# A change to a kernel

A Trainium2 kernel in raw Bass. Each change is traced through the code before it is run; then its result is given, and at the end why.

## The inputs

From the reference program:

~~~python
kernel_name = 'mk_seq_postln_d1_jaxref_r2_e5f0d8'
~~~

The reference program's inputs, by name, type and shape:

~~~text
L0_attn_x: float32 [2, 4096, 512]
L0_attn_h_filter: float32 [4, 512]
L0_attn_g_filter: float32 [4, 512]
L0_attn_h_synth: float32 [4, 512]
L0_attn_g_synth: float32 [4, 512]
L0_attn_norm_gamma: float32 [512]
L0_attn_norm_beta: float32 [512]
L0_ffn_w_gate: int32 [1536, 512]
L0_ffn_w_up: int32 [1536, 512]
L0_ffn_w_down: int32 [512, 1536]
~~~

## The kernel

This version passes the check below. Parts that the changes do not touch are left out, as marked.

~~~python
from contextlib import ExitStack
import concourse.bass as bass
from concourse import mybir
P = 128
BATCHES, SEQ, C = 2, 4096, 512
HID = 1536
NC = C // P
NH = HID // P
TOK = 1024
PER_BATCH = SEQ // TOK
ITERS = BATCHES * PER_BATCH
BLK = 512
SUBS = TOK // P
DSUB = BLK // P
M1 = TOK // 2
M2 = TOK // 4
XW = TOK + 6
LW = M1 + 2
QW = M2 + 3
HEAD = 32
LN_EPS = 1e-5
ATTN_EPS = 1e-6
X1_SCALE = 2048.0
H_SCALE = 0.125
WSCALE = 1.0 / 127.0
# ... lines 26 to 28 left out
F16 = mybir.dt.float16
# ... lines 30 to 35 left out
NEXT, NOW, ANA, LATE = "next iteration", "this iteration", "analysis", "close of the former analysis"
BESIDE = {
    (0, 0): [(NOW, "xbeta", 4), (NOW, "norm1", 4), (NOW, "norm1q", 4), (LATE, "keys", 0), (NEXT, "bands", 0),
             (NOW, "xbeta", 5)],
    (0, 1): [(NOW, "norm1", 5), (NOW, "norm1q", 5), (NOW, "norm2", 4), (NOW, "normq", 4),
# ... lines 41 to 54 stand in the diff
    (0, 15): [(NEXT, "attend", 1), (NEXT, "synth2", 1)],
    (1, 0): [(NEXT, "synth1b", 0)],
    (1, 1): [(NEXT, "attend", 2), (NEXT, "synth2", 2)],
    (1, 2): [(NEXT, "synth1b", 1)],
    (1, 3): [(NEXT, "attend", 3), (NEXT, "synth2", 3)],
    (1, 5): [(NEXT, "synth1b", 2), (NEXT, "xbeta", 0)],
    (1, 6): [(NEXT, "xbeta", 1)],
    (1, 7): [(NEXT, "synth1b", 3), (NEXT, "xbeta", 2)],
    (1, 8): [(ANA, "band2", 0), (NEXT, "xbeta", 3)],
# ... lines 64 to 75 stand in the diff
        (THEN, "turn", 0), (THEN, "turn", 1), (THIS, "conv1", 3), (THIS, "out1", 3), (THEN, "turn", 2),
        (THEN, "turn", 3), (THIS, "band2", 0), (THIS, "band2", 1), (THIS, "conv2", 2), (THIS, "cast", 0),
        (THEN, "kv", 0), (THIS, "conv2", 3), (THEN, "kv_add", 0), (THIS, "mix", 0), (THIS, "out2", 2), (THIS, "out2", 3),
        (THIS, "exp", 0)]
FIRST_MIX = [("dens", 0), ("h_conv", 2), ("attend", 0), ("h_conv", 3)]
for _c in range(NC):
    FIRST_MIX += [("synth2", _c)] + ([("attend", _c + 1)] if _c + 1 < NC else []) + \
# ... lines 83 to 96 stand in the diff
            return ctx.enter_context(nc.sbuf_tensor(name, shape, dt))
        def sem(name):
            return ctx.enter_context(nc.semaphore(name))
        w16 = sb("w16", [P, PIECES * PW], F16)
        coef = sb("coef", [P, NC, NCOEF])
        gamma_b = sb("gamma_b", [P, C])
        beta_b = sb("beta_b", [P, C])
        edge_sb = sb("edge_sb", [P, 2 * ITERS])
        ident = sb("ident", [P, P])
        mask = sb("mask", [P, P])
# ... lines 107 to 109 left out
        l1 = sb("l1", [P, NC, LW])
        l2 = sb("l2", [P, NC, M2])
        h2 = sb("h2", [P, NC, M2])
        keys = sb("keys", [P, NC, M2])
        kv_sum = sb("kv_sum", [P, NC * P])
# ... lines 115 to 124 stand in the diff
        h1_mem = sb("h1_mem", [P, NC * LW])
# ... lines 126 to 133 stand in the diff
        rs1 = sb("rs1", [P, SUBS, 5])
        rs2 = sb("rs2", [P, SUBS, 6])
        x1_hi = sb("x1_hi", [P, 2, NC, BLK], F16)
        x1_lo = sb("x1_lo", [P, 2, NC, BLK], F16)
        hid = sb("hid", [P, 2 * NH * BLK], F16)
        h_hi = hid[:, 0:NH * BLK].rearrange("p (k n) -> p k n", k=NH)
        h_lo = hid[:, NH * BLK:2 * NH * BLK].rearrange("p (k n) -> p k n", k=NH)
# ... lines 141 to 146 left out
        ps_gu = [[ctx.enter_context(nc.psum_tensor(f"ps_{n}{k}", [P, BLK], F32)) for n in ("gate", "up")]
                 for k in range(2)]
        ps_d = [ctx.enter_context(nc.psum_tensor(f"ps_down{k}", [P, C], F32)) for k in range(2)]
        ps_x = ctx.enter_context(nc.psum_tensor("ps_x", [P, 512], F32))
        ps_y = ctx.enter_context(nc.psum_tensor("ps_y", [P, 512], F32))
        ld_const, zero_pads = sem("ld_const"), sem("zero_pads")
        ld_w = [sem(f"ld_w{n}") for n in range(3)]
        ld_xa = [sem(f"ld_xa{c}") for c in range(NC)]
        ld_xb, ld_q, ld_h2 = sem("ld_xb"), sem("ld_q"), sem("ld_h2")
        ld_xt = [sem(f"ld_xt{n}") for n in range(4)]
        st_q, st_h2 = sem("st_q"), sem("st_h2")
        st_out = [sem(f"st_out{t}") for t in range(DSUB)]
        set_dve, set_pool, coef_ready, w_cast = sem("set_dve"), sem("set_pool"), sem("coef_ready"), sem("w_cast")
        sums_zero = sem("sums_zero")
        l1_first, band2_first, low1_step, band2_step = (sem("l1_first"), sem("band2_first"), sem("low1_step"),
                                                        sem("band2_step"))
        exp_done, keys_step, turned, turn_out = sem("exp_done"), sem("keys_step"), sem("turned"), sem("turn_out")
        kv_ready, kv_added, blocks_step = sem("kv_ready"), sem("kv_added"), sem("blocks_step")
# ... lines 165 to 180 stand in the diff
        var3, rstd3, shift3, out_done = sem("var3"), sem("rstd3"), sem("shift3"), sem("out_done")
        def hold(eng, semaphore, value):
            eng.wait_ge(semaphore, value)
            eng.nop(nofuse=True)
        def before(steps):
            def run(names, index, batch):
                for name, n in names:
                    if name in steps:
                        steps[name](index, batch, n)
# ... lines 190 to 206 left out
        def first(index):
            return isinstance(index, int) and index == 0
        def closed_before(j, batch):
            return batch == 0 or (isinstance(j, int) and j == PER_BATCH)
# ... lines 211 to 232 left out
        def _(sp):
            def load_xa(a, c):
                sp.dma_start(xa[:, c, :], x_chan[:, bass.ds(a, 1), c, :]).then_inc(ld_xa[c], 16)
            def low1(a, batch, p):
# ... lines 237 to 241 left out
            def keys_store(a, batch, _):
                at = (a - PER_BATCH * batch) * M2 + 1
                hold(sp, band2_step, (a + 1) * NC * N_BAND2)
                sp.dma_start(h2_dram[:, batch, :, bass.ds(at, M2)], h2[:, :, :]).then_inc(st_h2, 16)
                hold(sp, keys_step, (a + 1) * N_KEYS)
                sp.dma_start(q_dram[:, batch, :, bass.ds(at, M2)], keys[:, :, :]).then_inc(st_q, 16)
            def load_xb(j):
                sp.dma_start(xb[:, :, :], x_chan[:, bass.ds(j, 1), :, :].rearrange("p a c n -> p (a c) n")
                             ).then_inc(ld_xb, 16)
            def load_bands(j, batch):
                at = (j - PER_BATCH * batch) * M2
                hold(sp, st_q, 16 * PER_BATCH * (batch + 1))
                hold(sp, st_h2, 16 * PER_BATCH * (batch + 1))
                sp.dma_start(q_in[:, :, :], q_dram[:, batch, :, bass.ds(at, QW)]).then_inc(ld_q, 16)
# ... lines 256 to 266 stand in the diff
                for n in range(3):
                    if not first(a):
                        hold(sp, w_cast, 3 * a)
                    sp.dma_start(stage[:, n * PW:(n + 1) * PW], weights[:, bass.ds((a * 3 + n) * PW, PW)]
                                 ).then_inc(ld_w[n], 16)
            def out1(a, batch, c):
                if c == 3:
                    low1(a, batch, 1)
            def first_bands(a, batch, _):
                if isinstance(a, int) and a == PER_BATCH - 1:
                    hold(sp, zero_pads, 64)
                    load_bands(0, 0)
                    for t in range(4):
                        load_xt(0, t)
# ... lines 281 to 293 stand in the diff
                for at, width in ((0, 1), (SEQ // 4 + 1, 2)):
                    sp.dma_start(dram[:, :, :, at:at + width], zeros[:, 0:8 * width].rearrange(
                        "p (b c w) -> p b c w", b=BATCHES, c=NC), allow_slow_non_contiguous=True
# ... lines 297 to 303 stand in the diff
                    for k in range(NH + DSUB):
                        if (b, k) == (0, 0) and more:
                            hold(sp, syn1a_step, N_SYN1A * NC * (i + 1))
                            load_xb(i + 1)
                        beside(b, k, i, batch, analysis, last, steps)
                        if k >= NH:
                            t = k - NH
                            B = 2 * i + b
                            hold(sp, out_done, DSUB * B + t + 1)
                            sp.dma_start(out[bass.ds(B * BLK + t * P, P), :], z[:, t, :]).then_inc(st_out[t], 16)
# ... lines 314 to 317 left out
        def _(pe):
            def turn(a, batch, c):
                bank = (ps_x, ps_y)[c % 2]
                if c == 0:
                    pe.wait_ge(keys_step, (a + 1) * N_KEYS - 1)
                    if batch == 1:
                        pe.wait_ge(s_out, SUBS * (a - PER_BATCH) + 6)
# ... lines 325 to 331 stand in the diff
                    mm = pe.transpose(bank[:, n * P:(n + 1) * P], src, ident[:, :])
                mm.then_inc(turned, 1)
            def kv(a, batch, _):
                pe.wait_ge(turn_out, NC * (a + 1))
                for c in range(NC):
                    for n in range(2):
                        mm = pe.matmul(ps_x[:, c * P:(c + 1) * P], kvt[:, c, n * P:(n + 1) * P],
                                       kvt[:, c, (2 + n) * P:(3 + n) * P], start=(n == 0), stop=(n == 1))
                mm.then_inc(kv_ready, 1)
# ... lines 341 to 365 stand in the diff
                if t == 0:
                    pe.wait_ge(syn1b_step, N_SYN1B * NC * (j + 1))
                    pe.wait_ge(att_done, NC * (j + 1))
                else:
                    pe.wait_ge(s_out, SUBS * j + t)
                if t == 6 and batch == 0:
                    pe.wait_ge(kv_added, j + PER_BATCH + 1)
# ... lines 373 to 397 stand in the diff
                        w = w16[:, (g * NC + c) * PW + k * P:(g * NC + c) * PW + (k + 1) * P]
                        pe.matmul(ps_gu[k % 2][g][:, :], w, x1_hi[:, b, c, :], start=(c == 0), stop=False)
                        mm = pe.matmul(ps_gu[k % 2][g][:, :], w, x1_lo[:, b, c, :], start=False, stop=(c == NC - 1))
                mm.then_inc(gu_ready, 1)
            def down(B, t, chunks):
                if chunks[0] == 0:
                    pe.wait_ge(z_done, DSUB * B + t + 1)
                for k in chunks:
                    if t == 0 and k >= NH - 3:
                        pe.wait_ge(hi_done, NH * B + k + 1)
                        pe.wait_ge(lo_done, NH * B + k + 1)
                    elif t == 0 and k == 0:
                        pe.wait_ge(hi_done, NH * B + NH - 3)
                        pe.wait_ge(lo_done, NH * B + NH - 3)
                    w = w16[:, 2 * NC * PW + k * C:2 * NC * PW + (k + 1) * C]
                    pe.matmul(ps_d[t % 2][:, :], h_hi[:, k, t * P:(t + 1) * P], w, start=(k == 0), stop=False)
                    mm = pe.matmul(ps_d[t % 2][:, :], h_lo[:, k, t * P:(t + 1) * P], w, start=False,
                                   stop=(k == NH - 1))
                if chunks[-1] == NH - 1:
                    mm.then_inc(d_ready, 1)
# ... lines 418 to 427 left out
            def conv1(a, batch, c):
                half = LW // 2
                pe.wait_ge(ld_xa[c], 16 * (a + 1))
                for n in range(2):
                    for k in range(4):
                        at = 2 * n * half + k
                        mm = pe.matmul(ps_gu[c - 2][n][:, 0:half], diag(8 * (c - 2) + k),
                                       xa[:, c, at:at + 2 * half - 1:2], start=(k == 0), stop=(k == 3))
                mm.then_inc(conv1_ready, 1)
            def conv2(a, batch, c):
                pe.wait_ge(low1_step, (2 * a + 2) * N_LOW1)
                for g in range(2):
                    for k in range(4):
                        mm = pe.matmul(ps_d[c - 2][:, g * M2:(g + 1) * M2], diag(8 * (c - 2) + 4 * g + k),
                                       l1[:, c, k:k + 2 * M2 - 1:2], start=(k == 0), stop=(k == 3))
                mm.then_inc(conv2_ready, 1)
            def h_conv(j, batch, c):
                half = LW // 2
                pe.wait_ge(ld_xb, 16)
                pe.wait_ge(l1_first, NC * PER_BATCH + c + 1)
                for n in range(2):
                    for k in range(4):
                        at = 2 * n * half + k
# ... lines 451 to 457 stand in the diff
            run(FIRST_MIX + FIRST_NORM, 0, 0)
            pe.wait_ge(w_cast, PIECES)
            iterations(pe, body)
        @block.scalar
        def _(act):
            def first_tap(dst, src, c, tap, done):
                nc.scalar.activation(dst, src, ACT.Copy, scale=coef[:, c, tap:tap + 1]).then_inc(done, 1)
            def low1(a, batch, p):
# ... lines 466 to 470 left out
            def band2(a, batch, c):
# ... lines 472 to 478 left out
            def exp(a, batch, _):
                act.wait_ge(band2_step, NC * N_BAND2 * (a + 1))
                nc.scalar.activation(keys[:, :, :], keys[:, :, :], ACT.Exp).then_inc(exp_done, 1)
            def turn(a, batch, c):
                act.wait_ge(turned, NC * a + c + 1)
                if c == 0:
                    if batch == 1:
                        act.wait_ge(syn1a_step, N_SYN1A * NC * (a - PER_BATCH + 1))
                    if not first(a):
                        act.wait_ge(kv_ready, a)
                nc.scalar.activation(kvt[:, c, :], (ps_x, ps_y)[c % 2][:, :], ACT.Copy).then_inc(turn_out, 1)
            def high1(j, batch, p):
                if p == 0:
# ... lines 492 to 494 left out
                    if closed_before(j, batch):
                        act.wait_ge(kv_ready, j + PER_BATCH)
                for c in (2 * p, 2 * p + 1):
                    first_tap(h1[:, c, :], xb[:, c, 0:2 * LW - 1:2], c, G0, h1_first)
            def synth2(j, batch, c):
                if c == 0:
                    act.wait_ge(ld_h2, 16 * (j + 1))
                if not (isinstance(j, int) and NC * j + c < 2):
                    act.wait_ge(syn1b_step, N_SYN1B * (NC * j + c - 1))
# ... lines 504 to 514 stand in the diff
            def norm1q(j, batch, t):
                act.wait_ge(nmean1, SUBS * j + t + 1)
                nc.scalar.activation(junk[:, :], x1[:, t, :], ACT.Square, bias=rs1[:, t, 1:2],
                                     accum_out=rs1[:, t, 2:3]).then_inc(s_squares, 1)
            def normq(j, batch, t):
                act.wait_ge(nmean2, SUBS * j + t + 1)
                nc.scalar.activation(junk[:, :], x1[:, t, :], ACT.Square, bias=rs2[:, t, 1:2],
                                     accum_out=rs2[:, t, 2:3]).then_inc(r_squares, 1)
# ... lines 523 to 537 stand in the diff
                act.wait_ge(conv1_ready, 2 * a + c - 1)
                nc.scalar.activation(l1[:, c, 0:half], ps_gu[c - 2][0][:, 0:half], ACT.Copy)
                nc.scalar.activation(l1[:, c, half:LW], ps_gu[c - 2][1][:, 0:half], ACT.Copy
                                     ).then_inc(l1_first, 1)
            def out2(a, batch, c):
                act.wait_ge(conv2_ready, 2 * a + c - 1)
                for g, band in enumerate((l2, h2)):
                    nc.scalar.activation(band[:, c, :], ps_d[c - 2][:, g * M2:(g + 1) * M2], ACT.Copy
                                         ).then_inc(band2_first, 1)
            def cast_weights(a, batch, _):
                if isinstance(a, int) and a == PER_BATCH:
                    return
                for n in range(3):
                    act.wait_ge(ld_w[n], 16 * (a + 1))
                    nc.scalar.activation(w16[:, bass.ds((a * 3 + n) * PW, PW)], stage[:, n * PW:(n + 1) * PW],
                                         ACT.Copy).then_inc(w_cast, 1)
# ... lines 554 to 565 left out
            run = before({**early, **late, "h_out": h_out})
            run(FIRST_MIX + FIRST_NORM, 0, 0)
            def square(B, t):
                act.wait_ge(nmean3, DSUB * B + t + 1)
                nc.scalar.activation(junk[:, :], z[:, t, :], ACT.Square, bias=rs3[:, t, 1:2],
                                     accum_out=rs3[:, t, 2:3]).then_inc(z_squares, 1)
            def normalise(B, t):
                act.wait_ge(shift3, DSUB * B + t + 1)
                nc.scalar.activation(z[:, t, :], z[:, t, :], ACT.Identity, bias=rs3[:, t, 5:6],
                                     scale=rs3[:, t, 4:5]).then_inc(out_done, 1)
            def body(i, batch, analysis, last):
                for b in range(2):
                    B = 2 * i + b
                    for k in range(NH):
                        act.wait_ge(gu_ready, NH * B + k + 1)
                        nc.scalar.activation(gate_s[:, k % 2, :], ps_gu[k % 2][0][:, :], ACT.Silu,
                                             scale=WSCALE / X1_SCALE).then_inc(silu_done, 1)
                        beside(b, k, i, batch, analysis, last, early)
                        act.wait_ge(h_mul, NH * B + k + 3)
                        nc.scalar.activation(h_hi[:, k, :], h_f[:, k % 2, :], ACT.Copy).then_inc(hi_done, 1)
                        beside(b, k, i, batch, analysis, last, late)
                    for t in range(DSUB):
# ... lines 588 to 591 left out
                        if t > 0:
                            normalise(B, t - 1)
                        beside(b, NH + t + 0.5, i, batch, analysis, last, early)
                        beside(b, NH + t + 0.5, i, batch, analysis, last, late)
                    square(B, DSUB - 1)
                    normalise(B, DSUB - 1)
            iterations(act, body)
        @block.gpsimd
        def _(pool):
# ... lines 601 to 607 stand in the diff
                                        ).then_inc(diag_ready, 1)
            def xbeta(j, batch, t):
                pool.wait_ge(ld_xt[t % 4], 16 * (2 * j + t // 4 + 1))
                nc.gpsimd.tensor_tensor(xt[:, t % 4, :], xt[:, t % 4, :], beta_b[:, :], ALU.add
                                        ).then_inc(x_beta, 1)
            def norm1(j, batch, t):
                pool.wait_ge(s_out, SUBS * j + t + 1)
                nc.gpsimd.tensor_tensor(rs1[:, t, 1:2], rs1[:, t, 0:1], minus_part[:, :], ALU.mult
                                        ).then_inc(nmean1, 1)
            def norm1q(j, batch, t):
                n = SUBS * j + t + 1
                rs = rs1[:, t, :]
                hold(pool, s_squares, n)
                nc.gpsimd.tensor_scalar(rs[:, 3:4], rs[:, 2:3], 1.0 / C, LN_EPS, ALU.mult, ALU.add
# ... lines 622 to 627 stand in the diff
                                        ).then_inc(nmean2, 1)
            def scale_and_shift(rs, n, squares, eps, shrink, var, rstd, shift):
                hold(pool, squares, n)
                nc.gpsimd.tensor_scalar(rs[:, 3:4], rs[:, 2:3], shrink / C, eps * shrink, ALU.mult, ALU.add
                                        ).then_inc(var, 1)
                pool.wait_ge(var, n)
                nc.gpsimd.tensor_tensor(rs[:, 4:5], rs[:, 3:4], minus_half[:, :], ALU.pow).then_inc(rstd, 1)
                pool.wait_ge(rstd, n)
                nc.gpsimd.tensor_tensor(rs[:, 5:6], rs[:, 1:2], rs[:, 4:5], ALU.mult).then_inc(shift, 1)
# ... lines 637 to 643 stand in the diff
                    for k in range(NH + DSUB):
                        beside(b, k, i, batch, analysis, last, steps)
                        if k >= NH:
                            t = k - NH
                            n = DSUB * (2 * i + b) + t + 1
                            beside(b, k + 0.5, i, batch, analysis, last, steps)
                            pool.wait_ge(z_done, n + 2)
                            nc.gpsimd.tensor_tensor(rs3[:, t, 1:2], rs3[:, t, 0:1], minus_part[:, :], ALU.mult
                                                    ).then_inc(nmean3, 1)
                            scale_and_shift(rs3[:, t, :], n, z_squares, LN_EPS * X1_SCALE ** 2, 1.0,
                                            var3, rstd3, shift3)
            iterations(pool, body)
        @block.vector
        def _(dve):
            V = nc.vector
# ... lines 659 to 665 stand in the diff
                                ).then_inc(coef_ready, 1)
            dve.wait_ge(coef_ready, 6)
            for t in range(DSUB):
                V.memset(h_f[:, 0, t:t + 1], 0.0).then_inc(st_out[t], 16)
            def tap(acc, src, c, n, add=None):
                return V.scalar_tensor_tensor(out=acc, in0=src, scalar=coef[:, c, n:n + 1],
                                              in1=acc if add is None else add, op0=ALU.mult, op1=ALU.add)
# ... lines 673 to 687 left out
            def low1(a, batch, p):
                pair_taps(l1, xa, p, H0, a, l1_first, low1_step, (2 * a + p) * N_LOW1)
            def band2(a, batch, c):
# ... lines 691 to 702 left out
                V.tensor_scalar(keys[:, c, :], l2[:, c, :], 0.0, None, ALU.min).then_inc(band2_step, 1)
            def keys_sum(a, batch, _):
# ... lines 705 to 710 left out
                V.tensor_tensor(z_sum[:, :], z_sum[:, :], z_part[:, :], ALU.add).then_inc(keys_step, 1)
            def kv(a, batch, _):
                dve.wait_ge(kv_ready, a + 1)
                V.tensor_tensor(kv_sum[:, :], ps_x[:, :], kv_sum[:, :], ALU.add).then_inc(kv_added, 1)
            def blocks(a, batch, _):
                dve.wait_ge(kv_added, PER_BATCH * (batch + 1))
                V.tensor_tensor(kv_blocks[:, :, :], kv_sum[:, :].rearrange("p (c n) -> p c n", c=NC),
# ... lines 718 to 739 stand in the diff
                tap(odd, h_[:, 1:1 + u], c, T23).then_inc(syn2_step, 1)
                dve.wait_ge(syn2_step, n + 1)
                tap(even, h_[:, 2:2 + u], c, T0 + 3).then_inc(syn2_step, 1)
                dve.wait_ge(att_done, NC * j + c + 1)
                dve.wait_ge(syn2_step, n + 2)
                tap(odd, a_[:, 0:u], c, S01).then_inc(syn2_step, 1)
                dve.wait_ge(syn2_step, n + 3)
                tap(even, a_[:, 0:u], c, S0).then_inc(syn2_step, 1)
                dve.wait_ge(syn2_step, n + 4)
                tap(odd, a_[:, 1:1 + u], c, S23).then_inc(syn2_step, 1)
                dve.wait_ge(syn2_step, n + 5)
                tap(even, a_[:, 1:1 + u], c, S12).then_inc(syn2_step, 1)
                dve.wait_ge(syn2_step, n + 7)
                tap(even, a_[:, 2:2 + u], c, S0 + 3).then_inc(syn2_step, 1)
                dve.wait_ge(syn2_step, n + 8)
                edges(low[:, c % 2, :], j).then_inc(syn2_step, 1)
            def synth1a(j, batch, c):
# ... lines 757 to 759 left out
                if c == 0 and not first(j):
                    dve.wait_ge(s_ready, SUBS * j)
# ... lines 762 to 769 left out
            def synth1b(j, batch, c):
# ... lines 771 to 773 left out
                dve.wait_ge(syn2_step, (NC * j + c + 1) * N_SYN2)
# ... lines 775 to 784 left out
            def norm2(j, batch, t):
                s = SUBS * j + t
                dve.wait_ge(s_squares, s + 1)
                V.scalar_tensor_tensor(out=x1[:, t, :], in0=x1[:, t, :], scalar=rs1[:, t, 1:2],
                                       in1=gamma_b[:, :], op0=ALU.add, op1=ALU.mult).then_inc(s_centred, 1)
                dve.wait_ge(s_centred, s + 1)
                dve.wait_ge(x_beta, s + 1)
                dve.wait_ge(rstd1, s + 1)
# ... lines 793 to 806 stand in the diff
            def out2(a, batch, c):
                dve.wait_ge(band2_first, 2 * (NC * a + c + 1))
                V.tensor_scalar(keys[:, c, :], l2[:, c, :], 0.0, None, ALU.min).then_inc(band2_step, N_BAND2)
            def kv_add(a, batch, _):
                kv(a, batch, 0)
                if isinstance(a, int) and a == PER_BATCH - 1:
                    blocks(a, batch, 0)
                    dve.wait_ge(blocks_step, N_BLOCKS)
                    V.memset(kv_sum[:], 0.0).then_inc(sums_zero, 1)
                    V.memset(z_sum[:], 0.0).then_inc(sums_zero, 1)
# ... lines 817 to 825 left out
            run = before({**steps, "h_out": h_out})
            run(FIRST_MIX + FIRST_NORM, 0, 0)
            def body(i, batch, analysis, last):
                for b in range(2):
                    B = 2 * i + b
                    for k in range(NH):
# ... lines 832 to 835 left out
                        V.scalar_tensor_tensor(out=h_f[:, k % 2, :], in0=ps_gu[k % 2][1][:, :],
                                               scalar=WSCALE * H_SCALE / X1_SCALE, in1=gate_s[:, k % 2, :],
                                               op0=ALU.mult, op1=ALU.mult).then_inc(h_mul, 1)
# ... lines 839 to 845 left out
                    for t in range(DSUB):
# ... lines 847 to 850 left out
                        dve.wait_ge(st_out[t], 16 * (B + 1))
# ... lines 852 to 856 left out
def kernel(L0_attn_x, L0_attn_h_filter, L0_attn_g_filter, L0_attn_h_synth, L0_attn_g_synth,
# ... lines 858 to 864 left out
    x_chan = np.stack([padded[:, j // PER_BATCH, :, j % PER_BATCH * TOK:j % PER_BATCH * TOK + XW]
                       for j in range(ITERS)], axis=1)
    taps = np.stack([np.asarray(f).reshape(4, NC, P) for f in
                     (L0_attn_h_filter, L0_attn_g_filter, L0_attn_h_synth, L0_attn_g_synth)])
    taps = np.ascontiguousarray(taps.transpose(3, 2, 0, 1).reshape(P, NC, 16))
    gamma = np.ascontiguousarray(np.broadcast_to(np.asarray(L0_attn_norm_gamma), (P, C)))
    beta = np.ascontiguousarray(np.broadcast_to(np.asarray(L0_attn_norm_beta), (P, C)))
    wg = np.asarray(L0_ffn_w_gate).reshape(HID, NC, P).transpose(2, 1, 0).reshape(P, NC * HID)
    wu = np.asarray(L0_ffn_w_up).reshape(HID, NC, P).transpose(2, 1, 0).reshape(P, NC * HID)
    wd = np.asarray(L0_ffn_w_down).reshape(C, NH, P).transpose(2, 1, 0).reshape(P, NH * C)
    weights = np.ascontiguousarray(np.concatenate([wg, wu, wd], axis=1))
    edge = np.ones((P, ITERS, 2), np.float32)
    edge[:, 0::PER_BATCH, 0] = 0.0
    edge[:, PER_BATCH - 1::PER_BATCH, 1] = 0.0
# ... lines 879 to 892 stand in the diff
    mixer_ffn(nc, *args, out)
    result = run_bass_kernel_spmd(nc, [arrays], core_ids=[0])
    return result.results[0]["out"].reshape(BATCHES, SEQ, C)
~~~

## The check

Each version is built for the chip and then run in the instruction-level simulator with its race detector on. The run must end, and the outputs must be finite and agree with the reference within bounds. A version can fail by a data race, a semaphore race, a deadlock, NaN or inf, wrong values, a read of memory that it has not written, or a refusal by the build. The simulator fills memory that was never written with NaN and refuses most reads of bytes that still belong to an earlier tile. The race detector takes semaphore waits and drains, with what follows from them, as order. Queue order serves between TensorE's matmuls and transposes, except in the row-tile case below; on another engine it does not order a compute instruction's write after an earlier compute instruction's read, whatever the distance. It also counts as data races, when nothing orders them, two engines on one PSUM bank and 32-partition quadrant, reads included; two matmuls from different row tiles of one tiling mode into one bank and quadrant; and two Pool instructions in which different Q7 cores both read or both write the same 16 partitions, the cores being counted from each operand's start partition. A wait on an engine's compute instruction covers its earlier compute instructions. Most reads of SBUF or PSUM bytes last written under another tensor's name are refused, padding included.

## Change 1, to the kernel above

~~~diff
--- before.py
+++ after.py
@@ -41,14 +41,16 @@
              (ANA, "low1", 0)],
     (0, 2): [(NOW, "normx", 4), (NOW, "norm2", 5), (NOW, "normq", 5), (LATE, "turn", 0), (LATE, "turn", 1),
              (ANA, "low1", 1)],
-    (0, 3): [(NOW, "normx", 5), (LATE, "turn", 2), (LATE, "turn", 3), (NOW, "xbeta", 6)],
-    (0, 4): [(LATE, "kv", 0), (LATE, "blocks", 0), (NOW, "norm3", 4), (NOW, "xbeta", 7), (NEXT, "high1", 0)],
-    (0, 5): [(NOW, "norm3", 5), (NOW, "norm1", 6), (NOW, "norm1q", 6)],
+    (0, 3): [(NOW, "normx", 5), (LATE, "turn", 2), (LATE, "turn", 3), (NOW, "norm3", 4)],
+    (0, 4): [(LATE, "kv", 0), (LATE, "blocks", 0), (NOW, "norm3", 5), (NOW, "reload", 4), (NOW, "xbeta", 6),
+             (NEXT, "high1", 0)],
+    (0, 5): [(NOW, "reload", 5), (NOW, "norm1", 6), (NOW, "norm1q", 6), (NOW, "xbeta", 7)],
     (0, 6): [(NOW, "norm1", 7), (NOW, "norm1q", 7), (NOW, "norm2", 6), (NOW, "normq", 6), (NEXT, "high1", 1)],
     (0, 7): [(NOW, "normx", 6), (NOW, "norm2", 7), (NOW, "normq", 7)],
-    (0, 8): [(NOW, "normx", 7), (NEXT, "dens", 0)],
-    (0, 10): [(NOW, "norm3", 6), (NEXT, "synth1a", 0)],
-    (0, 11): [(NOW, "norm3", 7), (NEXT, "synth1a", 1)],
+    (0, 8): [(NOW, "normx", 7), (NOW, "norm3", 6), (NEXT, "dens", 0)],
+    (0, 9): [(NOW, "norm3", 7), (NOW, "reload", 6)],
+    (0, 10): [(NOW, "reload", 7), (NEXT, "synth1a", 0)],
+    (0, 11): [(NEXT, "synth1a", 1)],
     (0, 12): [(NEXT, "synth1a", 2)],
     (0, 13): [(NEXT, "attend", 0), (NEXT, "synth2", 0)],
     (0, 14): [(NEXT, "synth1a", 3)],
@@ -64,12 +66,12 @@
     (1, 9): [(NEXT, "norm1", 0), (NEXT, "norm1q", 0), (ANA, "band2", 1)],
     (1, 10): [(NEXT, "norm1", 1), (NEXT, "norm1q", 1), (NEXT, "norm2", 0), (NEXT, "normq", 0), (ANA, "band2", 2)],
     (1, 11): [(NEXT, "norm1", 2), (NEXT, "norm1q", 2), (NEXT, "normx", 0), (NEXT, "norm2", 1), (NEXT, "normq", 1)],
-    (1, 12): [(NEXT, "normx", 1), (NEXT, "norm2", 2), (NEXT, "normq", 2), (ANA, "band2", 3)],
+    (1, 12): [(NEXT, "normx", 1), (NEXT, "norm2", 2), (NEXT, "normq", 2), (ANA, "band2", 3), (NEXT, "norm3", 0)],
     (1, 12.5): [(NEXT, "norm1", 3), (NEXT, "norm1q", 3)],
-    (1, 13): [(NEXT, "norm3", 0), (NEXT, "normx", 2), (NEXT, "norm2", 3), (NEXT, "normq", 3)],
-    (1, 14): [(NEXT, "norm3", 1), (NEXT, "normx", 3)],
-    (1, 15): [(NEXT, "norm3", 2)],
-    (1, 15.5): [(NEXT, "norm3", 3), (ANA, "exp", 0)],
+    (1, 13): [(NEXT, "norm3", 1), (NEXT, "reload", 0), (NEXT, "normx", 2), (NEXT, "norm2", 3), (NEXT, "normq", 3)],
+    (1, 14): [(NEXT, "norm3", 2), (NEXT, "reload", 1), (NEXT, "normx", 3)],
+    (1, 15): [(NEXT, "norm3", 3), (NEXT, "reload", 2)],
+    (1, 15.5): [(NEXT, "reload", 3), (ANA, "exp", 0)],
 }
 THEN, THIS = "former analysis", "this analysis"
 OPEN = [(THIS, "weights", 0), (THEN, "keys", 0), (THIS, "low1", 0), (THIS, "conv1", 2), (THIS, "out1", 2),
@@ -83,14 +85,14 @@
                  [("synth1a", _c), ("synth1b", _c)] + ([("h_out", _c + 2)] if _c < 2 else [])
 FIRST_NORM = [("xbeta", t) for t in range(DSUB)] + [(name, t) for t in range(DSUB) for name in ("norm1", "norm1q")]
 for _s in range(DSUB + 3):
-    FIRST_NORM += [(name, _s - lag) for name, lag in (("norm2", 0), ("normq", 0), ("normx", 1), ("norm3", 3))
+    FIRST_NORM += [(name, _s - lag) for name, lag in (("norm2", 0), ("normq", 0), ("normx", 1), ("norm3", 1), ("reload", 1))
                    if 0 <= _s - lag < DSUB]
 N_HIGH1, N_LOW1, N_BAND2, N_SYN2, N_SYN1A, N_SYN1B, N_KEYS, N_BLOCKS = 8, 8, 7, 9, 5, 5, 5, 5
 AHEAD = PER_BATCH + 1
-HEADS = C // HEAD
-def mixer_ffn(nc, x_tok, x_chan, taps, gamma, beta, edge, weights, identity, block_mask, head_mask, head_spread,
-              out):
+CHUNK_HEADS = P // HEAD
+def mixer_ffn(nc, x_tok, x_chan, taps, gamma, beta, edge, weights, identity, block_mask, head_mask, out):
     q_dram = nc.dram_tensor("q_scratch", [P, BATCHES, NC, SEQ // 4 + 3], F32, kind="Internal").ap()
+    den_dram = nc.dram_tensor("den_scratch", [P, QW], F32, kind="Internal").ap()
     h2_dram = nc.dram_tensor("h2_scratch", [P, BATCHES, NC, SEQ // 4 + 3], F32, kind="Internal").ap()
     with ExitStack() as ctx:
         def sb(name, shape, dt=F32):
@@ -115,10 +117,9 @@
         z_part = sb("z_part", [P, NC])
         z_sum = sb("z_sum", [P, NC])
         kv_blocks = sb("kv_blocks", [P, NC, P])
-        z_heads = sb("z_heads", [P, NC, HEADS])
-        head_of = sb("head_of", [P, NC, HEADS])
-        spread = sb("spread", [HEADS, NC, P])
-        den = sb("den", [HEADS, QW])
+        z_heads = sb("z_heads", [P, NC, HEAD])
+        head_of = sb("head_of", [P, HEAD])
+        den = sb("den", [P, QW])
         xb = sb("xb", [P, NC, XW])
         q_in = sb("q_in", [P, NC, QW])
         h2_in = sb("h2_in", [P, NC, QW])
@@ -126,8 +127,9 @@
         h1 = h1_mem[:, :].rearrange("p (c n) -> p c n", c=NC)
         kvt = h1_mem[:, 0:NC * 4 * P].rearrange("p (c n) -> p c n", c=NC)
         low = sb("low", [P, 2, LW])
-        att = sb("att", [P, 2, QW])
+        att = sb("att", [P, NC, QW])
         xt = sb("xt", [P, 4, C])
+        x1_tok = xt[:, :, :].rearrange("p t c -> p (t c)").bitcast(F16).rearrange("p (t w c) -> p t w c", t=4, w=2)
         s_chan = sb("s_chan", [P, NC, TOK])
         x1 = sb("x1", [P, SUBS, C])
         junk = sb("junk", [P, C], F16)
@@ -165,16 +167,16 @@
         diag_ready, conv1_ready, conv2_ready = sem("diag_ready"), sem("conv1_ready"), sem("conv2_ready")
         h_conv_ready = sem("h_conv_ready")
         h1_first, low_first, high1_step = sem("h1_first"), sem("low_first"), sem("high1_step")
-        den_ready, den_step, qk_ready, rden_out, att_done = (sem("den_ready"), sem("den_step"), sem("qk_ready"),
-                                                             sem("rden_out"), sem("att_done"))
+        den_ready, den_step, qk_ready, att_done = sem("den_ready"), sem("den_step"), sem("qk_ready"), sem("att_done")
+        st_den, ld_att = sem("st_den"), [sem(f"ld_att{c}") for c in range(NC)]
         syn2_step, syn1a_step, syn1b_step = sem("syn2_step"), sem("syn1a_step"), sem("syn1b_step")
         s_ready, s_out, nmean1, s_squares, s_centred = (sem("s_ready"), sem("s_out"), sem("nmean1"),
                                                         sem("s_squares"), sem("s_centred"))
         var1, rstd1, x_beta = sem("var1"), sem("rstd1"), sem("x_beta")
         r_ready, nmean2, r_squares, var2, rstd2, shift2 = (sem("r_ready"), sem("nmean2"), sem("r_squares"),
                                                            sem("var2"), sem("rstd2"), sem("shift2"))
-        x1_ready, x1_turned, x1_hi_ready, x1_lo_ready = (sem("x1_ready"), sem("x1_turned"), sem("x1_hi_ready"),
-                                                         sem("x1_lo_ready"))
+        x1_ready, x1_hi_ready, x1_lo_ready = sem("x1_ready"), sem("x1_hi_ready"), sem("x1_lo_ready")
+        x1_turned = [[sem(f"x1_turned{w}{t}") for t in range(DSUB)] for w in range(2)]
         gu_ready, silu_done, h_mul, hi_done, lo_done = (sem("gu_ready"), sem("silu_done"), sem("h_mul"),
                                                         sem("hi_done"), sem("lo_done"))
         d_ready, z_done, nmean3, z_squares = sem("d_ready"), sem("z_done"), sem("nmean3"), sem("z_squares")
@@ -256,11 +258,28 @@
                 sp.dma_start(h2_in[:, :, :], h2_dram[:, batch, :, bass.ds(at, QW)]).then_inc(ld_h2, 16)
             def load_xt(j, t):
                 sp.dma_start(xt[:, t % 4, :], x_tok[bass.ds(j * TOK + t * P, P), :]).then_inc(ld_xt[t % 4], 16)
-            def after_norm2(j, batch, t):
+            def norm3(j, batch, t):
+                b, u = t // DSUB, t % DSUB
+                if not first(j):
+                    hold(sp, gu_ready, NH * (2 * j + b - 1))
+                for w, (x1_part, ready) in enumerate(((x1_hi, x1_hi_ready), (x1_lo, x1_lo_ready))):
+                    hold(sp, ready, SUBS * j + t + 1)
+                    sp.dma_start_transpose(x1_part[:, b, :, u * P:(u + 1) * P], x1_tok[:, u, w, :]
+                                           ).then_inc(x1_turned[w][u], 16)
+            def reload(j, batch, t):
                 if isinstance(j, int) and j == ITERS - 1 and t >= 4:
                     return
-                hold(sp, r_ready, SUBS * j + t + 1)
+                for w in range(2):
+                    hold(sp, x1_turned[w][t % DSUB], 16 * (2 * j + t // DSUB + 1))
                 load_xt(j + (t + 4) // SUBS, (t + 4) % SUBS)
+            def dens(j, batch, _):
+                hold(sp, den_step, 2 * (j + 1))
+                sp.dma_start(den_dram[:, :], den[:, :]).then_inc(st_den, 16)
+                hold(sp, st_den, 16 * (j + 1))
+                for c in range(NC):
+                    rows = den_dram[c * HEAD:c * HEAD + CHUNK_HEADS, :]
+                    sp.dma_start(att[:, c, :], rows[:, None, :].to_broadcast([CHUNK_HEADS, HEAD, QW])
+                                 ).then_inc(ld_att[c], 16)
             def load_weights(a, batch, _):
                 if isinstance(a, int) and a == PER_BATCH:
                     return
@@ -281,13 +300,13 @@
             def next_bands(j, batch, _):
                 hold(sp, syn2_step, N_SYN2 * NC * j)
                 load_bands(j, batch)
-            steps = {"low1": low1, "keys": keys_store, "norm2": after_norm2, "bands": next_bands}
+            steps = {"low1": low1, "keys": keys_store, "norm3": norm3, "reload": reload, "dens": dens,
+                     "bands": next_bands}
             run = before(steps)
             for c in range(NC):
                 load_xa(0, c)
             for dst, src in ((coef[:, :, 0:16], taps), (edge_sb[:, :], edge), (ident[:, :], identity),
-                             (mask[:, :], block_mask), (head_of[:, :, :], head_mask),
-                             (spread[:, :, :], head_spread), (gamma_b[:, :], gamma), (beta_b[:, :], beta)):
+                             (mask[:, :], block_mask), (head_of[:, :], head_mask), (gamma_b[:, :], gamma), (beta_b[:, :], beta)):
                 sp.dma_start(dst, src).then_inc(ld_const, 16)
             hold(sp, set_dve, 1)
             for dram in (q_dram, h2_dram):
@@ -297,7 +316,7 @@
                         ).then_inc(zero_pads, 16)
             load_xb(0)
             before_analyses(sp, {**steps, "out1": out1, "weights": load_weights, "kv": first_bands})
-            run(FIRST_NORM, 0, 0)
+            run(FIRST_MIX + FIRST_NORM, 0, 0)
             def body(i, batch, analysis, last):
                 more = not (last and batch == 1)
                 for b in range(2):
@@ -325,7 +344,7 @@
                     elif not first(a):
                         pe.wait_ge(kv_added, a)
                 if c == 1 and batch == 1:
-                    pe.wait_ge(x1_lo_ready, SUBS * (a - PER_BATCH) + 4)
+                    pe.wait_ge(den_step, 2 * (a - PER_BATCH + 1))
                 if c >= 2:
                     pe.wait_ge(turn_out, NC * a + c - 1)
                 for n, src in enumerate((keys[:, c, 0:P], keys[:, c, P:2 * P], l2[:, c, 0:P], l2[:, c, P:2 * P])):
@@ -341,25 +360,20 @@
             def dens(j, batch, _):
                 pe.wait_ge(ld_q, 16 * (j + 1))
                 pe.wait_ge(blocks_step, N_BLOCKS * (batch + 1))
-                if first(j):
-                    pe.wait_ge(turn_out, NC * PER_BATCH)
-                else:
-                    pe.wait_ge(x1_lo_ready, SUBS * j - 2)
+                if closed_before(j, batch):
+                    pe.wait_ge(turn_out, NC * (j + PER_BATCH))
                 for c in range(NC):
-                    mm = pe.matmul(ps_y[0:HEADS, 0:QW], z_heads[:, c, :], q_in[:, c, :], start=(c == 0),
-                                   stop=(c == NC - 1))
+                    mm = pe.matmul(ps_y[c * HEAD:(c + 1) * HEAD, 0:QW], z_heads[:, c, :], q_in[:, c, :],
+                                   start=True, stop=True)
                 mm.then_inc(den_ready, 1)
             def attend(j, batch, c):
                 if c == 0:
-                    pe.wait_ge(den_step, 2 * (j + 1))
                     if first(j):
                         pe.wait_ge(kv_added, PER_BATCH)
                     else:
-                        pe.wait_ge(x1_lo_ready, SUBS * j)
                         pe.wait_ge(s_out, SUBS * j)
                 else:
                     pe.wait_ge(att_done, NC * j + c)
-                pe.matmul(ps_y[:, 0:QW], spread[:, c, :], den[:, :], start=True, stop=True)
                 pe.matmul(ps_x[:, 0:QW], kv_blocks[:, c, :], q_in[:, c, :], start=True, stop=True
                           ).then_inc(qk_ready, 1)
             def norm1(j, batch, t):
@@ -373,25 +387,12 @@
                 for c in range(NC):
                     mm = pe.transpose(ps_x[:, c * P:(c + 1) * P], s_chan[:, c, t * P:(t + 1) * P], ident[:, :])
                 mm.then_inc(s_ready, 1)
-            def norm3(j, batch, t):
-                s = SUBS * j + t
-                pe.wait_ge(x1_ready, s + 1)
-                if t == 0:
-                    pe.wait_ge(att_done, NC * (j + 1))
-                else:
-                    pe.wait_ge(x1_lo_ready, s)
-                if t == 6 and not (isinstance(j, int) and j == ITERS - 1):
-                    pe.wait_ge(den_step, 2 * (j + 1) + 1)
-                if t == 4 and batch == 0:
-                    pe.wait_ge(turn_out, NC * (j + PER_BATCH + 1))
-                for c in range(NC):
-                    mm = pe.transpose(ps_y[:, c * P:(c + 1) * P], x1[:, t, c * P:(c + 1) * P], ident[:, :])
-                mm.then_inc(x1_turned, 1)
-            steps = {"turn": turn, "kv": kv, "dens": dens, "attend": attend, "norm1": norm1, "norm3": norm3}
+            steps = {"turn": turn, "kv": kv, "dens": dens, "attend": attend, "norm1": norm1}
             def gate_up(B, b, k):
                 if k == 0:
-                    pe.wait_ge(x1_hi_ready, DSUB * (B + 1))
-                    pe.wait_ge(x1_lo_ready, DSUB * (B + 1))
+                    for u in range(DSUB):
+                        pe.wait_ge(x1_turned[0][u], 16 * (B + 1))
+                        pe.wait_ge(x1_turned[1][u], 16 * (B + 1))
                 pe.wait_ge(h_mul, NH * B + k + 1)
                 for g in range(2):
                     for c in range(NC):
@@ -451,7 +452,7 @@
                         mm = pe.matmul(ps_gu[c - 2][n][:, 0:half], diag(8 * (c - 2) + 4 + k),
                                        xb[:, c, at:at + 2 * half - 1:2], start=(k == 0), stop=(k == 3))
                 mm.then_inc(h_conv_ready, 1)
-            pe.wait_ge(ld_const, 128)
+            pe.wait_ge(ld_const, 112)
             pe.wait_ge(diag_ready, 16)
             before_analyses(pe, {**steps, "conv1": conv1, "conv2": conv2})
             run = before({**steps, "h_conv": h_conv})
@@ -504,11 +505,6 @@
                 u = M2 + 1
                 first_tap(low[:, c % 2, 0:2 * u - 1:2], h2_in[:, c, 0:u], c, T01, low_first)
                 first_tap(low[:, c % 2, 1:2 * u:2], h2_in[:, c, 0:u], c, T0, low_first)
-            def attend(j, batch, c):
-                act.wait_ge(qk_ready, NC * j + c + 1)
-                if not (isinstance(j, int) and NC * j + c < 2):
-                    act.wait_ge(syn2_step, N_SYN2 * (NC * j + c - 1))
-                nc.scalar.activation(att[:, c % 2, :], ps_y[:, 0:QW], ACT.Copy).then_inc(rden_out, 1)
             def norm1(j, batch, t):
                 act.wait_ge(s_ready, SUBS * j + t + 1)
                 nc.scalar.activation(x1[:, t, :], ps_x[:, :], ACT.Copy, accum_out=rs1[:, t, 0:1]).then_inc(s_out, 1)
@@ -523,15 +519,11 @@
             def normx(j, batch, t):
                 act.wait_ge(shift2, SUBS * j + t + 1)
                 act.wait_ge(r_squares, SUBS * j + t + 1)
+                nc.scalar.activation(x1_tok[:, t % DSUB, 0, :], x1[:, t, :], ACT.Identity, bias=rs2[:, t, 5:6],
+                                     scale=rs2[:, t, 4:5]).then_inc(x1_hi_ready, 1)
                 nc.scalar.activation(x1[:, t, :], x1[:, t, :], ACT.Identity, bias=rs2[:, t, 5:6],
                                      scale=rs2[:, t, 4:5]).then_inc(x1_ready, 1)
-            def norm3(j, batch, t):
-                act.wait_ge(x1_turned, SUBS * j + t + 1)
-                nc.scalar.activation(x1_hi[:, t // DSUB, :, (t % DSUB) * P:(t % DSUB + 1) * P],
-                                     ps_y[:, :].rearrange("p (c n) -> p c n", c=NC), ACT.Copy
-                                     ).then_inc(x1_hi_ready, 1)
-            early = {"low1": low1, "band2": band2, "high1": high1, "attend": attend, "synth2": synth2,
-                     "norm1": norm1, "norm3": norm3, "turn": turn}
+            early = {"low1": low1, "band2": band2, "high1": high1, "synth2": synth2, "norm1": norm1, "turn": turn}
             late = {"exp": exp, "norm1q": norm1q, "normq": normq, "normx": normx}
             def out1(a, batch, c):
                 half = LW // 2
@@ -601,7 +593,7 @@
             nc.gpsimd.memset(minus_half[:], -0.5).then_inc(set_pool, 1)
             nc.gpsimd.memset(minus_part[:], -1.0 / C).then_inc(set_pool, 1)
             pool.wait_ge(set_pool, 2)
-            pool.wait_ge(ld_const, 128)
+            pool.wait_ge(ld_const, 112)
             for n in range(16):
                 c = 2 + n // 8
                 nc.gpsimd.tensor_tensor(diag(n), ident[:, :], coef[:, c, n % 8:n % 8 + 1].to_broadcast([P, P]), ALU.mult
@@ -622,6 +614,12 @@
                                         ).then_inc(var1, 1)
                 pool.wait_ge(var1, n)
                 nc.gpsimd.tensor_tensor(rs[:, 4:5], rs[:, 3:4], minus_half[:, :], ALU.pow).then_inc(rstd1, 1)
+            def normx(j, batch, t):
+                n = SUBS * j + t + 1
+                pool.wait_ge(x1_ready, n)
+                pool.wait_ge(x1_hi_ready, n)
+                nc.gpsimd.tensor_tensor(x1_tok[:, t % DSUB, 1, :], x1[:, t, :], x1_tok[:, t % DSUB, 0, :],
+                                        ALU.subtract).then_inc(x1_lo_ready, 1)
             def norm2(j, batch, t):
                 pool.wait_ge(r_ready, SUBS * j + t + 1)
                 nc.gpsimd.tensor_tensor(rs2[:, t, 1:2], rs2[:, t, 0:1], minus_part[:, :], ALU.mult
@@ -637,7 +635,8 @@
             def normq(j, batch, t):
                 scale_and_shift(rs2[:, t, :], SUBS * j + t + 1, r_squares, LN_EPS, X1_SCALE ** -2,
                                 var2, rstd2, shift2)
-            steps = {"norm1": norm1, "norm1q": norm1q, "xbeta": xbeta, "norm2": norm2, "normq": normq}
+            steps = {"norm1": norm1, "norm1q": norm1q, "xbeta": xbeta, "norm2": norm2, "normq": normq,
+                    "normx": normx}
             before(steps)(FIRST_NORM, 0, 0)
             def body(i, batch, analysis, last):
                 for b in range(2):
@@ -659,7 +658,7 @@
             V.memset(zeros[:], 0.0).then_inc(set_dve, 1)
             V.memset(kv_sum[:], 0.0).then_inc(h_mul, 2)
             V.memset(z_sum[:], 0.0).then_inc(z_done, 2)
-            dve.wait_ge(ld_const, 128)
+            dve.wait_ge(ld_const, 112)
             for dst, a, b in ((S12, S0 + 1, S0 + 2), (S01, S0, S0 + 1), (S23, S0 + 2, S0 + 3),
                               (T12, T0 + 1, T0 + 2), (T01, T0, T0 + 1), (T23, T0 + 2, T0 + 3)):
                 V.tensor_tensor(coef[:, :, dst:dst + 1], coef[:, :, a:a + 1], coef[:, :, b:b + 1], ALU.add
@@ -718,22 +717,25 @@
                                 mask[:, None, :].to_broadcast([P, NC, P]), ALU.mult).then_inc(blocks_step, 1)
                 dve.wait_ge(keys_step, N_KEYS * PER_BATCH * (batch + 1))
                 for c in range(NC):
-                    V.tensor_scalar(z_heads[:, c, :], head_of[:, c, :], z_sum[:, c:c + 1], None, ALU.mult
+                    V.tensor_scalar(z_heads[:, c, :], head_of[:, :], z_sum[:, c:c + 1], None, ALU.mult
                                     ).then_inc(blocks_step, 1)
             def high1(j, batch, p):
                 pair_taps(h1, xb, p, G0, j, h1_first, high1_step, (2 * j + p) * N_HIGH1)
             def dens(j, batch, _):
                 dve.wait_ge(den_ready, j + 1)
-                V.tensor_scalar(den[:, :], ps_y[0:HEADS, 0:QW], ATTN_EPS, None, ALU.add).then_inc(den_step, 1)
+                if not first(j):
+                    dve.wait_ge(st_den, 16 * j)
+                V.tensor_scalar(den[:, :], ps_y[:, 0:QW], ATTN_EPS, None, ALU.add).then_inc(den_step, 1)
                 dve.wait_ge(den_step, 2 * j + 1)
                 V.reciprocal(den[:, :], den[:, :]).then_inc(den_step, 1)
             def attend(j, batch, c):
-                dve.wait_ge(rden_out, NC * j + c + 1)
-                V.tensor_tensor(att[:, c % 2, :], ps_x[:, 0:QW], att[:, c % 2, :], ALU.mult).then_inc(att_done, 1)
+                dve.wait_ge(qk_ready, NC * j + c + 1)
+                dve.wait_ge(ld_att[c], 16 * (j + 1))
+                V.tensor_tensor(att[:, c, :], ps_x[:, 0:QW], att[:, c, :], ALU.mult).then_inc(att_done, 1)
             def synth2(j, batch, c):
                 n = (NC * j + c) * N_SYN2
                 u = M2 + 1
-                a_, h_ = att[:, c % 2, :], h2_in[:, c, :]
+                a_, h_ = att[:, c, :], h2_in[:, c, :]
                 odd, even = low[:, c % 2, 0:2 * u - 1:2], low[:, c % 2, 1:2 * u:2]
                 dve.wait_ge(low_first, 2 * (NC * j + c + 1))
                 tap(even, h_[:, 1:1 + u], c, T12).then_inc(syn2_step, 1)
@@ -793,14 +795,9 @@
                 V.scalar_tensor_tensor(out=x1[:, t, :], in0=x1[:, t, :], scalar=rs1[:, t, 4:5],
                                        in1=xt[:, t % 4, :], op0=ALU.mult, op1=ALU.add,
                                        accum_out=rs2[:, t, 0:1]).then_inc(r_ready, 1)
-            def norm3(j, batch, t):
-                dve.wait_ge(x1_hi_ready, SUBS * j + t + 1)
-                cols = slice((t % DSUB) * P, (t % DSUB + 1) * P)
-                V.tensor_tensor(x1_lo[:, t // DSUB, :, cols], ps_y[:, :].rearrange("p (c n) -> p c n", c=NC),
-                                x1_hi[:, t // DSUB, :, cols], ALU.subtract).then_inc(x1_lo_ready, 1)
             steps = {"low1": low1, "band2": band2, "keys": keys_sum, "kv": kv, "blocks": blocks, "high1": high1,
                      "dens": dens, "attend": attend, "synth2": synth2, "synth1a": synth1a, "synth1b": synth1b,
-                     "norm2": norm2, "norm3": norm3}
+                     "norm2": norm2}
             def out1(a, batch, c):
                 dve.wait_ge(l1_first, NC * a + c + 1)
                 edges(l1[:, c, :], a).then_inc(low1_step, N_LOW1 // 2)
@@ -879,14 +876,12 @@
     edge = edge.reshape(P, 2 * ITERS)
     identity = np.eye(P, dtype=np.float32)
     block_mask = np.kron(np.eye(P // HEAD, dtype=np.float32), np.ones((HEAD, HEAD), np.float32))
-    head_of = (np.arange(C) // HEAD)[:, None] == np.arange(HEADS)[None, :]
-    head_mask = np.ascontiguousarray(head_of.reshape(NC, P, HEADS).transpose(1, 0, 2).astype(np.float32))
-    head_spread = np.ascontiguousarray(head_of.reshape(NC, P, HEADS).transpose(2, 0, 1).astype(np.float32))
+    head_mask = ((np.arange(P) // HEAD)[:, None] == np.arange(HEAD)[None, :]).astype(np.float32)
     nc = bacc.Bacc("TRN2", target_bir_lowering=False, num_devices=1, dynamic_dma_scratch_size=1024)
     arrays, args = {}, []
     for name, a in (("x_tok", x.reshape(BATCHES * SEQ, C)), ("x_chan", x_chan), ("taps", taps), ("gamma", gamma), ("beta", beta),
                     ("edge", edge), ("weights", weights), ("identity", identity), ("block_mask", block_mask),
-                    ("head_mask", head_mask), ("head_spread", head_spread)):
+                    ("head_mask", head_mask)):
         arrays[name] = a
         args.append(nc.dram_tensor(name, a.shape, mybir.dt.from_np(a.dtype), kind="ExternalInput").ap())
     out = nc.dram_tensor("out", (BATCHES * SEQ, C), F32, kind="ExternalOutput").ap()
~~~

### Trace

1. The hunks, in the diff's order.
- BESIDE (0,3) to (0,11): moves `norm3` and `xbeta`, adds `reload`. Touches `xt`.
- BESIDE (1,12) to (1,15.5): moves `norm3` earlier, adds `reload` 0 to 3.
- FIRST_NORM: `norm3` lag 1, `reload` lag 1. `den_dram` added, `head_spread` dropped.
- Buffers: `z_heads` [128,4,32], `head_of` [128,32], `den` [128,259], `att` four chunks wide, `x1_tok` a fp16 view of `xt`.
- Semaphores: `rden_out` goes; `st_den` and `ld_att[c]` come; `x1_turned` becomes 2x4.
- SP: `norm3` (DMA transposes), `reload`, `dens` (store and broadcast loads); `run(FIRST_MIX + FIRST_NORM)`; one constant load fewer.
- PE: `turn` waits on `den_step`; `dens` writes four quadrants of `ps_y`; the `spread` matmul and `norm3` go; `gate_up` waits on `x1_turned`.
- ACT: `attend` and `norm3` go; `normx` has two activations.
- Pool: a new `normx`; the constant wait becomes 112.
- DVE: constant wait, `z_heads`, `dens`, `attend` and `att` indices change; `norm3` goes.
- Host: a [128,32] head mask.

2. Constants. The SP tuple now holds coef, edge, ident, mask, head_of, gamma and beta: 7 loads, 16 x 7 = 112. All three waits say 112. Closed.

3. Denominator values. `head_mask` has column h set where p // 32 == h, so columns 0 to 3 are useful and 4 to 31 are zero. Chunk c writes `ps_y[c * HEAD:(c + 1) * HEAD, 0:QW]`, 32 partitions with `start=True`. The four outputs sit at 0, 32, 64 and 96, different column tiles and quadrants with one full row tile. Per the Trainium skill's PSUM page, the has_written clear is per bank and written quadrant, so no group clears another. Unused rows become 0 + 1e-6, with reciprocal 1e6, finite. The broadcast takes rows 32c to 32c+3, each repeated 32 times: 128 rows, matching heads 4c to 4c+3. Values hold.

4. Does anything order `den`, `den_dram` and `att` across iterations? SP holds `den_step` 2(j+1), then `st_den` 16(j+1), before the loads. For j=1, DVE waits `st_den` 16 before overwriting `den`. The j=0 loads of `den_dram` are covered because DVE `attend` waited `ld_att[c]` 16 for every c before DVE `dens(1)`, whose `den_step` SP awaits. The `synth2(0,c)` reads of `att` precede that DVE instruction, and a wait on it covers them. Closed by `hold(sp, den_step, 2 * (j + 1))`.

5. Banks after removed waits. `attend` c=0 still waits `s_out` 8j for `ps_x`, and later chunks wait `att_done`. PE `dens(j)` overwrites `ps_y`, last read by DVE `dens(j-1)`; PE already waited on `att_done`, a later DVE instruction. Where `turn` used `ps_y`, `turn_out` is awaited under `closed_before`. For batch 1, `turn` c=1 waits `den_step` 2(a-3), beyond the DVE read. No conflict here.

6. `x1_tok` over `xt`. Slot t is 512 x 4 = 2048 bytes, equal to 2 x 512 x 2. DVE `norm2` reads `xt[:, t % 4, :]` and raises `r_ready`; Pool turns it into `nmean2`, ACT squares, Pool makes `shift2`, and ACT `normx` waits `shift2`. The overwrite follows that read. `reload` waits for both transposes, 16(2j + t//4 + 1); for t=0, j=0 that is 16 and for t=4 it is 32. The Pool read of the high half is covered by `x1_lo_ready`, which SP held before the second transpose. The names belong to one tensor, `xt`. Closed.

7. Transposes. They are fp16, 128 partitions, into SBUF, from SP only, so a second transposing stream does not exist. Each reads a part after `x1_hi_ready` or `x1_lo_ready`. The destination of B=2j+b was last read by gate_up B-2, and `gu_ready` NH(2j+b-1) covers it. Semaphore `x1_turned[w][u]` gets its next 16 only after `reload` has seen the former count, so PE's 16(B+1) has one meaning. How the builder shapes the three-dimensional output is not printed; nothing is guessed.

8. ACT `normx`, traced for j=0, t=0:
`nc.scalar.activation(x1_tok[:, t % DSUB, 0, :], x1[:, t, :], ...).then_inc(x1_hi_ready, 1)`
`nc.scalar.activation(x1[:, t, :], x1[:, t, :], ...).then_inc(x1_ready, 1)`
The first reads `x1[:, 0, :]`, 512 fp32 columns on 128 partitions. The second writes exactly those bytes. Is there a wait between them? The waits on `shift2` 1 and `r_squares` 1 both stand before the first instruction, so they order the earlier Square read and not the new one. `x1_hi_ready` is awaited only by Pool and SP, and neither wait holds ACT back. Nothing from another engine stands between. The check takes queue order as order only between TensorE instructions; on ACT it does not order a write after an earlier read at any distance. The write after read is therefore unordered. The in-place read and write inside the second instruction is no issue, but the pair is unordered. The same holds at j=0, t=1, in a middle case such as j=3, t=5 and at the last, j=7, t=7.

9. Pool `normx` waits `x1_ready` n and `x1_hi_ready` n, then subtracts the rounded half from the full value. It uses only SBUF operands, and all start at partition 0, so each Q7 core keeps to its own 16 partitions. Its own accesses are ordered, but it comes after the pair of step 8 and cannot order it.

10. Is every `reload` reached? SP's printed loop calls `beside(b, k, ...)` for integer k only, while Pool and ACT also call it with a half added. `(NEXT, "reload", 3)` stands at (1,15.5). If SP has no half call, `ld_xt[3]` receives initial, reload(0,3) and reload(0,7), 48 in all, and `xbeta(1,7)` waits 16 x 4 = 64 for ever. Lines 314 to 317 are left out and could hold such a call, so this is open. It could bite only in iteration 1, after the prologue.

11. Prologue order. For s=0 the list gives norm2 0 and normq 0; for s=1 it gives norm2 1, normq 1, normx 0, norm3 0, reload 0. ACT reaches `normx(0, 0)` once Pool supplies `shift2` 1. SP's `dens(0)` awaits PE and DVE work whose bands were loaded earlier by `first_bands`. No printed line stops the run before step 8 is met.

12. Weighing. The unordered pair on ACT is certain on every schedule and is met in the first normalisation, before the main loop. The possible hang of step 10 depends on unseen lines and comes later. The denominator path, the bank reuse and the transposes close on printed waits. The forecast is a data race on `x1[:, t, :]`, between the read of the new fp16 activation and the in-place write right after it.

Verdict before the run: it fails with a data race (chance of passing: 7 in 100).

### Result

The version deadlocked.

~~~text
DeadlockException: Deadlock detected!
simulate(): machine quiescent with 44 timeline(s) still parked — deadlock:
  core 0 I-1948: parked on SemWait { wait: SyncWait { sync_type: semaphore, id: 184, ant_name: Some("h_mul"), wait_mode: sem_ge_reg, wait_value: None, wait_reg: Some("PE_tmp_1945") }, receive_overhead_ns: 29 }
  core 0 I-420: parked on
~~~

## Trying a fix

Likely step 10's missing SP half call: `ld_xt[3]` starves `xbeta(1, 7)`, which would leave PE's register-valued wait on `h_mul` unmet; the message is cut at I-420. A repair must place `reload` 3 on an integer key. Step 8's unordered pair also gets its wait.

~~~diff
--- before.py
+++ after.py
@@ -71,6 +71,6 @@
     (1, 13): [(NEXT, "norm3", 1), (NEXT, "reload", 0), (NEXT, "normx", 2), (NEXT, "norm2", 3), (NEXT, "normq", 3)],
     (1, 14): [(NEXT, "norm3", 2), (NEXT, "reload", 1), (NEXT, "normx", 3)],
-    (1, 15): [(NEXT, "norm3", 3), (NEXT, "reload", 2)],
-    (1, 15.5): [(NEXT, "reload", 3), (ANA, "exp", 0)],
+    (1, 15): [(NEXT, "norm3", 3), (NEXT, "reload", 2), (NEXT, "reload", 3)],
+    (1, 15.5): [(ANA, "exp", 0)],
 }
 THEN, THIS = "former analysis", "this analysis"
@@ -522,4 +522,5 @@
                 nc.scalar.activation(x1_tok[:, t % DSUB, 0, :], x1[:, t, :], ACT.Identity, bias=rs2[:, t, 5:6],
                                      scale=rs2[:, t, 4:5]).then_inc(x1_hi_ready, 1)
+                act.wait_ge(x1_hi_ready, SUBS * j + t + 1)
                 nc.scalar.activation(x1[:, t, :], x1[:, t, :], ACT.Identity, bias=rs2[:, t, 5:6],
                                      scale=rs2[:, t, 4:5]).then_inc(x1_ready, 1)
~~~

At (1, 15) SP has already issued both transposes for slot 3, so `reload` 3 waits on nothing behind it, and `ld_xt[3]` reaches 64 for `xbeta(1, 7)`. ACT's wait on `x1_hi_ready` is met by the instruction just before it and orders the in-place write after the read. The remaining risk is an unordered access on a left-out line that lost its cover when `norm3` left PE, ACT and DVE. A pass is more likely than not. Chance of passing: 71 in 100.

The patched version passed the check.

The run confirms that issuing `reload` 3 at (1, 15) ends the deadlock; the patched version was not run on a chip. "must place `reload` 3 on an integer key" is too strong: a half-slot call in SP would also do. Lines 314 to 317 are left out, so that SP has none was inferred before the run; with such a call the move would have changed nothing that the hang turned on. The wait on ACT answers the printed rule of the check for a write after an earlier read, not the hang, and no run tested that hunk alone.

## Why change 1 failed

A wait whose increment is never issued is never met. An entry of `BESIDE` takes effect only on an engine that visits its slot and has the name in its `steps`. That SP does not visit half slots rests partly on left-out lines, and the passing run bears it out.

Before the change, SP loaded this slot of `xt` in `after_norm2`, under the name `norm2`, and `(NEXT, "norm2", 3)` stood at (1, 13), an integer slot. A chip would hang too.

The trace in hindsight. Step 10 had the right count, 48 against 64, but left it open in case the omitted lines held a half call, and step 12 ranked it below a race. The table gave a hint: before the change, the half slots held only `norm1`, `norm1q`, `norm3` and `exp`, none of them in SP's `steps`. The change made `reload` the first SP step on one.

Step 12 forecast a data race on the ACT pair of step 8, and the run reported a deadlock, so that forecast was wrong. By the printed rule of the check the pair is unordered. The patched version puts a wait between the two activations, so its pass does not show that the wait was needed. The Trainium skill's TensorE page calls ACT's queue strict FIFO, but nothing printed settles the pair on a chip.

To carry over. When a step is moved in or added to a table of slots, check that every engine with a part in it visits that slot, then count its semaphore up to each wait that needs it, past the first iteration too.
